# A change to a kernel

A Trainium2 kernel in raw Bass. Each change is traced through the code before it is run; then its result is given, and at the end why.

## The inputs

From the reference program:

~~~python
kernel_name = 'mk_decoder_preln_d2_seqx_r4_e1f229'
~~~

The reference program's inputs, by name, type and shape:

~~~text
x: float32 [8, 512, 256]
ctx_1024: float32 [8, 64, 256]
mask_Bx1xSxS2_bk1: bool [8, 1, 512, 64]
L0_attn_w_q: float32 [256, 1024]
L0_attn_w_k: float32 [256, 1024]
L0_attn_w_v: float32 [256, 1024]
L0_attn_w_proj: float32 [1024, 256]
L0_attn_b_proj: float32 [256]
L0_attn_ln_gamma: float32 [256]
L0_attn_ln_beta: float32 [256]
L0_xattn_Wq: float32 [256, 256]
L0_xattn_bq: float32 [256]
L0_xattn_Wk: float32 [256, 256]
L0_xattn_bk: float32 [256]
L0_xattn_Wv: float32 [256, 256]
L0_xattn_bv: float32 [256]
L0_ffn_W1: float32 [8, 1024, 256]
L0_ffn_b1: float32 [8, 1024]
L0_ffn_W2: float32 [8, 256, 1024]
L0_ffn_b2: float32 [8, 256]
L1_attn_gate_norm_w: float32 [256]
L1_attn_gate_in_norm_w: float32 [256]
L1_attn_gate_w: float32 [8, 256]
L1_attn_gp_norm_w: float32 [8, 256]
L1_attn_gp_w: float32 [8, 1024, 256]
L1_attn_dp_norm_w: float32 [8, 512]
L1_attn_dp_w: float32 [8, 256, 512]
L1_xattn_Wq: float32 [256, 256]
L1_xattn_bq: float32 [256]
L1_xattn_Wk: float32 [256, 256]
L1_xattn_bk: float32 [256]
L1_xattn_Wv: float32 [256, 256]
L1_xattn_bv: float32 [256]
L1_xattn_Wo: float32 [256, 256]
L1_xattn_bo: float32 [256]
L1_ffn_w1: float32 [1024, 256]
L1_ffn_b1: float32 [1024]
L1_ffn_w2: float32 [256, 1024]
L1_ffn_b2: float32 [256]
~~~

## The kernel

This version passes the check below. Parts that the changes do not touch are left out, as marked.

~~~python
from contextlib import ExitStack
import numpy as np
import concourse.bass as bass
from concourse import mybir
F32 = mybir.dt.float32
F16 = mybir.dt.float16
BF16 = mybir.dt.bfloat16
I32 = mybir.dt.int32
U32 = mybir.dt.uint32
U8 = mybir.dt.uint8
ALU = mybir.AluOpType
ACT = mybir.ActivationFunctionType
AX = mybir.AxisListType
RMAX = bass.bass_isa.ReduceOp.max
RADD = bass.bass_isa.ReduceOp.add
N_LAYERS = 6
P = 128
B, S, D = 8, 512, 256
TT = S // P
NT = B * TT
DC = D // P
SK = 64
# ... lines 23 to 27 left out
        self.X = self.sb("X", [P, NT + TT, D], F32)
        self.ident = self.sb("ident", [P, P], F32)
        self.ident16 = self.sb("ident16", [P, P], BF16)
        self.ones_row = self.sb("ones_row", [1, P], F32)
        self.ps = ctx.enter_context(nc.psum_tensor("ps", [P, 8, 512], F32))
# ... lines 33 to 38 left out
class LayerNorm:
# ... lines 40 to 44 left out
        self.half = core.sb(f"{tag}_half", [P, TT], F32, ctx)
        self.rstd = core.sb(f"{tag}_rstd", [P, TT], F32, ctx)
        self.tmp = core.sb(f"{tag}_tmp", [P, TT], F32, ctx)
    def statistics(self, dve, rows):
        nc = self.core.nc
        for t in range(TT):
            nc.vector.bn_stats(self.stats[:, t, :], rows(t))
        dve.drain()
        for t in range(TT):
            nc.vector.bn_aggr(self.mean_var[:, t, :], self.stats[:, t, :])
        dve.drain()
    def inverse_root(self, dve):
        nc = self.core.nc
        nc.vector.tensor_scalar(self.var[:], self.mean_var[:, :, 1], self.eps, None, ALU.add)
        dve.drain()
        rsqrt(nc, dve, self.rstd[:], self.var[:], self.half[:], self.tmp[:])
    def normalise(self, nc, t, out, row):
        return nc.vector.tensor_scalar(out, row, self.mean_var[:, t, 0:1], self.rstd[:, t:t + 1],
                                       ALU.subtract, ALU.mult)
# ... lines 64 to 76 left out
def load_block(core, x):
    nc = core.nc
    with ExitStack() as ctx:
        loaded = core.sem("stream_loaded")
        blank = core.sem("constants_blank")
        made = core.sem("constants_made")
        with nc.Block() as block:
# ... lines 84 to 96 left out
            def _(pool):
                nc.gpsimd.memset(core.ident[:], 0.0).then_inc(blank, 1)
                pool.wait_ge(blank, 1)
                nc.gpsimd.affine_select(out=core.ident[:], in_=core.ident[:], compare_op=ALU.not_equal, fill=1.0,
                                        base=0, pattern=[[-1, P]], channel_multiplier=1).then_inc(made, 1)
# ... lines 102 to 112 left out
def self_attention(core, w_q, w_k, w_v, w_proj, b_proj, gamma, beta):
    nc, X, ps, ident = core.nc, core.X, core.ps, core.ident
    H, HD = 16, 64
    HH = H * HD
    HC = HH // P
    KT = TT
    ROWS_UP, PROD_DOWN = 2.0 ** 8, 2.0 ** -16
    TOP_DOWN = 2.0 ** -15
    PROBS_UP = 8 * float(np.log(2.0))
    with ExitStack() as ctx:
# ... lines 123 to 126 left out
        wp = sb("wp", [P, HC, D])
        bias, gam, bet = (sb(n, [P, D]) for n in ("bias", "gam", "bet"))
        peak, peak_all = sb("peak", [P, 3]), sb("peak_all", [P, 3])
        power, up, down = sb("power", [P, 3], I32), sb("up", [P, 3], I32), sb("down", [P, 3], I32)
        s_scale, probs_up = sb("s_scale", [P, 1]), sb("probs_up", [P, 1])
        ln = LayerNorm(core, ctx, "a_ln", 1e-5)
        ln_y = LayerNorm(core, ctx, "a_lny", 1e-6)
# ... lines 134 to 136 left out
        qT, kT = sb("qT", [P, 2, HC, S], F16), sb("kT", [P, 2, HC, S], F16)
        v_hi = sb("v_hi", [P, KT, H, HD + 1], F16)
        v_lo = sb("v_lo", [P, KT, H, HD], F16)
        probs = sb("probs", [P, 2, KT, S])
        p_hi, p_lo = sb("p_hi", [P, 2, KT, S], F16), sb("p_lo", [P, 2, KT, S], F16)
        top = sb("top", [P, 3, TT])
        ident_down = sb("ident_down", [P, P])
        neg_up = sb("neg_up", [P, P], F16)
        diag = sb("diag", [P, 3, TT, P], F16)
        inv = sb("inv", [P, TT])
        o = sb("o", [P, TT, HH])
        oT = sb("oT", [P, 2, HC, P])
        w_in = [probs[:, 0].rearrange("p k q -> p (k q)"), probs[:, 1].rearrange("p k q -> p (k q)"),
                o[:, 0:2, :].rearrange("p t n -> p (t n)")]
        loaded = lasting("loaded")
        peaked, peaks_all, w_split = sem("peaked"), sem("peaks_all"), sem("w_split")
        xn_rows, xn_kept = sem("xn_rows"), sem("xn_kept")
        turned, xnT_hi, xnT_made = sem("turned"), sem("xnT_hi"), sem("xnT_made")
        proj_full, proj_hi, proj_made = sem("proj_full"), sem("proj_hi"), sem("proj_made")
        y_based = sem("y_based")
        max_full, max_taken, max_ready = sem("max_full"), sem("max_taken"), sem("max_ready")
        diag_ready = sem("diag_ready")
        st_full, st_taken, probs_ready, p_made = sem("st_full"), sem("st_taken"), sem("probs_ready"), sem("p_made")
        av_full, av_taken = sem("av_full"), sem("av_taken")
        oT_full, oT_full_dve, oT_act, oT_dve = sem("oT_full"), sem("oT_full_dve"), sem("oT_act"), sem("oT_dve")
        out_full, out_taken = sem("out_full"), sem("out_taken")
        z_ready = sem("z_ready")
        MAX0, ST0, AV, MISC = 0, 2, 6, 7
        GROUPS = 2 * HC + 2 * TT
        PARTS = ((0, 0), (0, 1), (1, 0))
        TURN_AT = (9, 11)
        with nc.Block() as block:
            @block.sync
            def _(sp):
                for dst, src in zip(w_in, (w_q, w_k, w_v)):
                    sp.dma_start(dst.rearrange("p (c n) -> p c n", n=HH), src.rearrange("(c p) n -> p c n", p=P)).then_inc(loaded, 16)
                sp.dma_start(wp[:], w_proj.rearrange("(c p) n -> p c n", p=P)).then_inc(loaded, 16)
# ... lines 174 to 200 stand in the diff
                                place = dict(start=(n == c == 0), stop=(n == len(PARTS) - 1 and c == DC - 1))
                                if g < 2 * HC:
                                    w = (wq, wk)[g % 2]
                                    last = nc.tensor.matmul(slot, w[:, i, c, (g // 2) * P:(g // 2 + 1) * P], xnT[:, j, c, :], **place)
                                else:
                                    t, half = divmod(g - 2 * HC, 2)
# ... lines 207 to 254 stand in the diff
                        pe.wait_ge(diag_ready, 1)
                        pe.sem_inc(diag_ready, -1)
                        key_scores(h, 0)
                        if h + 2 < H:
                            row_scores(h + 2, 1)
# ... lines 260 to 315 stand in the diff
                        slot = ps[:, ST0 + g % 4, :]
                        if g < 2 * HC:
                            dst = (qT, kT)[g % 2][:, 0, g // 2, :]
                        else:
                            t, half = divmod(g - 2 * HC, 2)
# ... lines 321 to 326 stand in the diff
                            act.sem_inc(st_full, -1)
                            scores = ps[:, ST0 + 2 * half:ST0 + 2 * half + 2, :]
                            part = slice(2 * half, 2 * half + 2)
                            nc.scalar.activation(p_hi[:, h % 2, part, :], scores, ACT.Exp, bias=probs_up[:], scale=s_scale[:])
# ... lines 331 to 343 stand in the diff
                    for t in tiles:
                        ln.normalise(nc, t, xn[:, t, :], X[:, b * TT + t, :])
                def rows_made():
                    dve.drain().then_inc(xn_rows, 1)
                    dve.drain().then_inc(xn_kept, 1)
                def turn_rest(c):
                    dve.wait_ge(xnT_hi, 1)
# ... lines 351 to 356 stand in the diff
                nc.vector.tensor_scalar(ident_down[:], ident[:], TOP_DOWN, None, ALU.mult)
                ln.statistics(dve, lambda t: X[:, t, :])
                ln.inverse_root(dve)
                normalise(0, range(TT))
                rows_made()
                dve.wait_ge(loaded, 16 * 7)
                for i in range(3):
                    nc.vector.tensor_reduce(peak[:, i:i + 1], w_in[i], AX.X, ALU.max, apply_absolute_value=True)
                dve.drain().then_inc(peaked, 1)
                for c in range(DC):
                    turn_rest(c)
                dve.wait_ge(peaks_all, 1)
                dve.sem_inc(peaks_all, -1)
                nc.vector.tensor_scalar(peak_all[:], peak_all[:], 2.0 ** -100, None, ALU.max)
                dve.drain()
                nc.vector.tensor_scalar(power[:], peak_all[:].bitcast(I32), 23, None, ALU.arith_shift_right)
                dve.drain()
                nc.vector.tensor_scalar(up[:], power[:], -1.0, 2.0 * 127 + 11, ALU.mult, ALU.add)
                nc.vector.tensor_scalar(down[:], power[:], -3.0, None, ALU.add)
                dve.drain()
                nc.vector.tensor_scalar(up[:], up[:], 23, None, ALU.logical_shift_left)
                nc.vector.tensor_scalar(down[:], down[:], 23, None, ALU.logical_shift_left)
                dve.drain()
                w_up, w_down = up[:].bitcast(F32), down[:].bitcast(F32)
                nc.vector.scalar_tensor_tensor(out=s_scale[:], in0=w_down[:, 0:1], scalar=HD ** -0.5, in1=w_down[:, 1:2],
                                               op0=ALU.mult, op1=ALU.mult)
                nc.vector.tensor_scalar(wp[:], wp[:], w_down[:, 2:3], None, ALU.mult)
                flat = lambda w, i: w[:, i].rearrange("p c n -> p (c n)")
                for i, w in enumerate((wq, wk, wv)):
                    nc.vector.tensor_scalar(flat(w, 0), w_in[i], w_up[:, i:i + 1], None, ALU.mult)
                dve.drain()
                for i, w in enumerate((wq, wk, wv)):
# ... lines 389 to 497 stand in the diff
                    seq = X[:, bass.ds(b * TT, TT), :]
                    nc.gpsimd.tensor_tensor(seq, seq, each(bet), ALU.add)
# ... lines 500 to 507 stand in the diff
        self.ln = LayerNorm(core, ctx, f"{tag}_ln", 1e-5)
        self.xn = core.sb(f"{tag}_xn", [P, TT, D], F32, ctx)
        self.xnT = core.sb(f"{tag}_xnT", [P, DC, S], F32, ctx)
        self.rows_made = core.sem(f"{tag}_rows_made", ctx)
        self.turned = core.sem(f"{tag}_turned", ctx)
        self.turned_out = core.sem(f"{tag}_turned_out", ctx)
    def rows(self, dve, b):
        ln, X = self.ln, self.core.X
        ln.statistics(dve, lambda t: X[:, b * TT + t, :])
        ln.inverse_root(dve)
        for t in range(TT):
            ln.normalise(self.core.nc, t, self.xn[:, t, :], X[:, b * TT + t, :])
        dve.drain().then_inc(self.rows_made, 1)
    def turn(self, pe):
        nc, ps = self.core.nc, self.core.ps
        pe.wait_ge(self.rows_made, 1)
        pe.sem_inc(self.rows_made, -1)
        for c in range(DC):
# ... lines 526 to 528 left out
            for t in range(TT):
                last = nc.tensor.transpose(ps[:, self.bank, t * P:(t + 1) * P],
                                           self.xn[:, t, c * P:(c + 1) * P], self.core.ident[:])
# ... lines 532 to 534 left out
    def turn_out(self, act):
        for c in range(DC):
            act.wait_ge(self.turned, 1)
            act.sem_inc(self.turned, -1)
            self.core.nc.scalar.activation(self.xnT[:, c, :], self.core.ps[:, self.bank, :],
                                           ACT.Copy).then_inc(self.turned_out, 1)
def cross_attention(core, context, w_q, b_q, w_k, b_k, w_v, b_v):
    nc, X, ps, ident = core.nc, core.X, core.ps, core.ident
    KEYS = B * SK
    CT = KEYS // P
    with ExitStack() as ctx:
# ... lines 546 to 550 left out
        peak, peak_all, step, per_step = (sb(n, [P, 3]) for n in ("peak", "peak_all", "step", "per_step"))
# ... lines 552 to 555 left out
        kT, wk_all = sb("kT", [P, DC, KEYS]), sb("wk_all", [P, DC, KEYS])
        bk_row = sb("bk_row", [1, KEYS])
        v = sb("v", [SK, B, D])
        top, sums, inv = (sb(n, [P, TT]) for n in ("top", "sums", "inv"))
        probs = sb("probs", [P, TT, SK])
        probsT = sb("probsT", [SK, S])
        loaded = lasting("loaded")
        peak_ready, peaks_all = sem("peak_ready"), sem("peaks_all")
        w_round, pre_full, pre_out, v_full, v_out = (sem(n) for n in ("w_round", "pre_full", "pre_out", "v_full", "v_out"))
        sc_full, less_top, exp_done, exp_pe = (sem(n) for n in ("sc_full", "less_top", "exp_done", "exp_pe"))
        pT_full, pT_out, out_full, out_done = (sem(n) for n in ("pT_full", "pT_out", "out_full", "out_done"))
        with nc.Block() as block:
            @block.sync
            def _(sp):
# ... lines 570 to 572 left out
                for dst, src in ((bq_col, b_q), (bk_col, b_k)):
                    for c in range(DC):
                        sp.dma_start(dst[:, c:c + 1], src[c * P:(c + 1) * P].unsqueeze(1)).then_inc(loaded, 16)
# ... lines 576 to 578 left out
            def _(pool):
                pool.wait_ge(peak_ready, 1)
                pool.sem_inc(peak_ready, -1)
                nc.gpsimd.partition_all_reduce(peak_all[:], peak[:], P, RMAX).then_inc(peaks_all, 1)
            @block.vector
            def _(dve):
# ... lines 585 to 589 left out
                dve.wait_ge(peaks_all, 1)
                dve.sem_inc(peaks_all, -1)
# ... lines 592 to 605 left out
                with dve.Fori(0, B) as b:
# ... lines 607 to 611 left out
                    nc.vector.tensor_tensor(probs[:], scores, top[:].unsqueeze(2).broadcast_to([P, TT, SK]),
                                            ALU.subtract).then_inc(less_top, 1)
# ... lines 614 to 620 left out
                    for t in range(TT):
                        dve.wait_ge(out_full, 1)
                        dve.sem_inc(out_full, -1)
# ... lines 624 to 628 left out
            def _(pe):
# ... lines 630 to 672 left out
                with pe.Fori(0, B) as b:
# ... lines 674 to 689 left out
                    for t in range(TT):
                        nc.tensor.matmul(ps[:, 2 + t, 0:D], probsT[:, t * P:(t + 1) * P], v[:, b, :],
                                         start=True, stop=True).then_inc(out_full, 1)
# ... lines 693 to 695 left out
            def _(act):
                act.wait_ge(loaded, 16 * 9)
                for c in range(DC):
                    act.wait_ge(pre_full, 1)
                    act.sem_inc(pre_full, -1)
                    nc.scalar.activation(cT[:, c, :], ps[:, c, :], ACT.Copy).then_inc(pre_out, 1)
# ... lines 702 to 704 left out
                nc.scalar.activation(wqT[:].rearrange("p c n -> p (c n)"), ps[:, 2, :], ACT.Copy).then_inc(pre_out, 1)
                for m in range(DC):
                    act.wait_ge(pre_full, 1)
                    act.sem_inc(pre_full, -1)
                    nc.scalar.activation(kT[:, m, :], ps[:, 3 + m, :], ACT.Identity, bias=bk_col[:, m:m + 1]).then_inc(pre_out, 1)
                for m in range(DC):
                    act.wait_ge(pre_full, 1)
                    act.sem_inc(pre_full, -1)
                    nc.scalar.activation(wk_all[:, m, :], ps[:, m, :], ACT.Copy).then_inc(pre_out, 1)
                act.wait_ge(pre_full, 1)
                act.sem_inc(pre_full, -1)
                nc.scalar.activation(bk_row[:], ps[0:1, 2, :], ACT.Copy).then_inc(pre_out, 1)
                with act.Fori(0, B) as b:
                    act.wait_ge(less_top, 1)
                    act.sem_inc(less_top, -1)
                    nc.scalar.activation(probs[:], probs[:], ACT.Exp, scale=D ** -0.5).then_inc(exp_done, 1)
# ... lines 721 to 724 left out
                    nc.scalar.activation(probsT[:], ps[0:SK, 1, :], ACT.Copy).then_inc(pT_out, 1)
def linear_pair(core, w_1, b_1, w_2, b_2):
    nc, X, ps, ident = core.nc, core.X, core.ps, core.ident
    F = 1024
    FC = F // P
    with ExitStack() as ctx:
# ... lines 731 to 745 left out
        out_full, out_done = sem("out_full"), sem("out_done")
        with nc.Block() as block:
            @block.sync
            def _(sp):
                sp.dma_start(b1_rows[:], b_1.rearrange("g (c p) -> (g c) p", p=P)).then_inc(b_loaded, 16)
                sp.dma_start(b2_row[:], b_2.unsqueeze(0)).then_inc(b_loaded, 16)
# ... lines 752 to 763 left out
            def _(pe):
                pe.wait_ge(b_loaded, 32)
                nc.tensor.transpose(ps[:, 0, 0:B * FC], b1_rows[:], ident[0:B * FC, 0:B * FC]).then_inc(b1_full, 1)
# ... lines 767 to 769 left out
                with pe.Fori(0, B // 2) as pair:
                    for j in range(2):
# ... lines 772 to 798 left out
                        for t in range(TT):
# ... lines 800 to 802 left out
                            nc.tensor.matmul(ps[:, t, 0:D], core.ones_row[:], bias[:], start=False,
                                             stop=True).then_inc(out_full, 1)
# ... lines 805 to 809 left out
            def _(act):
                ahead.turn_out(act)
                with act.Fori(0, B // 2) as pair:
                    for j in range(2):
                        for i in range(2):
                            act.wait_ge(w2T_full, 1)
                            act.sem_inc(w2T_full, -1)
                            nc.scalar.activation(w2T[:, 2 * i:2 * i + 2, :].rearrange("p c h -> p (c h)"), ps[:, i, :],
                                                 ACT.Copy).then_inc(w2T_act, 1)
                        for m in range(DC):
                            act.wait_ge(wT_full, 1)
                            act.sem_inc(wT_full, -1)
                            nc.scalar.activation(wT[:, m, :], ps[:, 4 + m, 0:D], ACT.Copy).then_inc(wT_out, 1)
# ... lines 823 to 849 left out
def quantise_rows(nc, dve, rows, peak, step, per_step, out, scale_tile):
    nc.vector.tensor_reduce(peak, rows, AX.X, ALU.max, apply_absolute_value=True)
# ... lines 852 to 859 left out
    for t in range(TT):
        part, factor = scale_tile(t)
# ... lines 862 to 864 left out
def experts(core, gate_norm, gate_in_norm, gate_w, up_norm, up_w, down_norm, down_w):
    nc, X, ps, ident, ident16 = core.nc, core.X, core.ps, core.ident, core.ident16
    E, I, K = 8, 512, 2
# ... lines 868 to 872 left out
    OC, IC = O // P, I // P
# ... lines 874 to 876 left out
    with ExitStack() as outer:
        slot = core.sb("m_slot", [P, K, NT], U32, outer)
        share = core.sb("m_share", [P, K, NT], F32, outer)
        with ExitStack() as ctx:
# ... lines 881 to 888 left out
            value, half, tmp, rstd = (sb(n, [P, NT]) for n in ("value", "half", "tmp", "rstd"))
# ... lines 890 to 901 left out
            top, sums, ones_col = sb("top", [P, NT]), sb("sums", [P, NT]), sb("ones_col", [P, NT])
            before = sb("before", [P, NT, E])
# ... lines 904 to 1364 left out
def masked_attention(core, context, mask, w_q, b_q, w_k, b_k, w_v, b_v, w_o, b_o):
    nc, X, ps, ident = core.nc, core.X, core.ps, core.ident
    H = 16
    HD = D // H
    HPC = P // HD
    KEYS = B * SK
    CT = KEYS // P
    PC = H * SK // P
    with ExitStack() as ctx:
# ... lines 1374 to 1384 left out
        kT = sb("kT", [P, DC, KEYS])
        k_blocks = sb("k_blocks", [P, DC, HPC, KEYS])
        v_blocks = sb("v_blocks", [P, B, D])
        qT = sb("qT", [P, DC, S])
        s = sb("s", [P, 2, H, SK])
        top, sums, inv = sb("top", [P, 2, H]), sb("sums", [P, H]), sb("inv", [P, H])
        pT = sb("pT", [P, PC, P])
        o, oT = sb("o", [P, D]), sb("oT", [P, DC, P])
        loaded, made = lasting("loaded"), sem("made")
# ... lines 1394 to 1397 left out
        pT_full, pT_out, av_full, o_made = (sem(n) for n in ("pT_full", "pT_out", "av_full", "o_made"))
        oT_full, oT_out, out_full, out_done = (sem(n) for n in ("oT_full", "oT_out", "out_full", "out_done"))
        SC, PT, AV, OT, OUT = 0, 2, 4, 5, 6
# ... lines 1401 to 1598 left out
    nc, X, ps, ident, ident16 = core.nc, core.X, core.ps, core.ident, core.ident16
# ... lines 1600 to 1607 left out
        ln = LayerNorm(core, ctx, "q_ln", 1e-5)
# ... lines 1609 to 1626 left out
        loaded = lasting("loaded")
# ... lines 1628 to 1630 left out
        rows_made, rows_used, xT_done = sem("rows_made"), sem("rows_used"), sem("xT_done")
# ... lines 1632 to 1636 left out
        h_full, z_made, h8_made, z_used, out_full, out_taken = (sem(n) for n in ("h_full", "z_made", "h8_made", "z_used", "out_full", "out_taken"))
# ... lines 1638 to 1891 left out
~~~

## The check

Each version is built for the chip and then run in the instruction-level simulator with its race detector on. The run must end, and the outputs must be finite and agree with the reference within bounds. A version can fail by a data race, a semaphore race, a deadlock, NaN or inf, wrong values, a read of memory that it has not written, or a refusal by the build. The simulator fills memory that was never written with NaN and refuses most reads of bytes that still belong to an earlier tile. The race detector takes semaphore waits and drains, with what follows from them, as order. Queue order serves between TensorE's matmuls and transposes, except in the row-tile case below; on another engine it does not order a compute instruction's write after an earlier compute instruction's read, whatever the distance. It also counts as data races, when nothing orders them, two engines on one PSUM bank and 32-partition quadrant, reads included; two matmuls from different row tiles of one tiling mode into one bank and quadrant; and two Pool instructions in which different Q7 cores both read or both write the same 16 partitions, the cores being counted from each operand's start partition. A wait on an engine's compute instruction covers its earlier compute instructions. Most reads of SBUF or PSUM bytes last written under another tensor's name are refused, padding included.

## Change 1, to the kernel above

~~~diff
--- before.py
+++ after.py
@@ -174,27 +174,88 @@
                 for dst, src in ((bias, b_proj), (gam, gamma), (bet, beta)):
                     sp.dma_start(dst[:], row_of(src)).then_inc(loaded, 16)
                 sp.wait_ge(loaded, 16 * 7)
+            TURN_HEADS = {6: 0, 8: 1, 10: 2, 12: 3}
+            PROJECT = {8: 0, 10: 1, 12: 2, 14: 3}
+            ADD_Y = {9: 0, 11: 1, 13: 2, 15: 3}
+            FIRST_MAXIMA = {16: (0, 0), 18: (0, 1), 20: (1, 0), 22: (1, 1)}
             @block.tensor
             def _(pe):
                 def turn_rows(c):
                     for t in range(TT):
                         last = nc.tensor.transpose(ps[:, MISC, t * P:(t + 1) * P], xn[:, t, c * P:(c + 1) * P], ident[:])
                     last.then_inc(turned, 1)
-                pe.wait_ge(xn_rows, 1)
-                pe.sem_inc(xn_rows, -1)
-                turn_rows(0)
-                pe.wait_ge(xnT_made, 1)
-                pe.sem_inc(xnT_made, -1)
-                turn_rows(1)
-                pe.wait_ge(w_split, 1)
-                pe.sem_inc(w_split, -1)
-                with pe.Fori(0, B) as b:
+                def row_scores(h, half):
+                    r, c = (h % 2) * HD, h // 2
+                    if h or half:
+                        pe.wait_ge(max_taken, 1)
+                        pe.sem_inc(max_taken, -1)
+                    for i in range(2):
+                        t = 2 * half + i
+                        last = nc.tensor.matmul(ps[:, MAX0 + i, :], qT[r:r + HD, 0, c, t * P:(t + 1) * P],
+                                                kT[r:r + HD, 0, c, :], start=True, stop=True)
+                    last.then_inc(max_full, 1)
+                def key_scores(h, half):
+                    r, c = (h % 2) * HD, h // 2
+                    if h:
+                        pe.wait_ge(st_taken, 1)
+                        pe.sem_inc(st_taken, -1)
+                    for k in (2 * half, 2 * half + 1):
+                        for n, (i, j) in enumerate(PARTS):
+                            nc.tensor.matmul(ps[:, ST0 + k, :], kT[r:r + HD, i, c, k * P:(k + 1) * P], qT[r:r + HD, j, c, :],
+                                             start=(n == 0), stop=False)
+                        last = nc.tensor.matmul(ps[:, ST0 + k, :], neg_up[:],
+                                                diag[:, h % 3].rearrange("p t q -> p (t q)"), start=False, stop=True)
+                    last.then_inc(st_full, 1)
+                def values(h):
+                    pe.wait_ge(p_made, 2)
+                    pe.sem_inc(p_made, -2)
+                    if h:
+                        pe.wait_ge(av_taken, 1)
+                        pe.sem_inc(av_taken, -1)
+                    for t in range(TT):
+                        at = t * (HD + 1)
+                        for k in range(KT):
+                            hi, lo = (part[:, h % 2, k, t * P:(t + 1) * P] for part in (p_hi, p_lo))
+                            nc.tensor.matmul(ps[:, AV, at:at + HD + 1], hi, v_hi[:, k, h, :], start=(k == 0), stop=False)
+                            nc.tensor.matmul(ps[:, AV, at:at + HD], hi, v_lo[:, k, h, :], start=False, stop=False)
+                            last = nc.tensor.matmul(ps[:, AV, at:at + HD + 1], lo, v_hi[:, k, h, :], start=False,
+                                                    stop=(k == KT - 1))
+                    last.then_inc(av_full, 1)
+                def turn_heads(t):
+                    if t:
+                        pe.wait_ge(oT_act, 1)
+                        pe.sem_inc(oT_act, -1)
+                        pe.wait_ge(oT_dve, 1)
+                        pe.sem_inc(oT_dve, -1)
+                    for c in range(HC):
+                        last = nc.tensor.transpose(ps[:, MAX0 + c // 4, (c % 4) * P:(c % 4 + 1) * P],
+                                                   o[:, t, c * P:(c + 1) * P], ident[:])
+                        if c == 3:
+                            last.then_inc(oT_full, 1)
+                    last.then_inc(oT_full_dve, 1)
+                def project(t):
+                    if t == TT - 1:
+                        pe.wait_ge(oT_act, 1)
+                        pe.sem_inc(oT_act, -1)
+                        pe.wait_ge(oT_dve, 1)
+                        pe.sem_inc(oT_dve, -1)
+                    if t >= 2:
+                        pe.wait_ge(out_taken, 1)
+                        pe.sem_inc(out_taken, -1)
+                    for c in range(HC):
+                        last = nc.tensor.matmul(ps[:, AV + t % 2, 0:D], oT[:, t % 2, c, :], wp[:, c, :],
+                                                start=(c == 0), stop=(c == HC - 1))
+                    last.then_inc(out_full, 1)
+                def products(finish):
                     pe.wait_ge(xnT_made, 1)
                     pe.sem_inc(xnT_made, -1)
                     for g in range(GROUPS):
                         if g >= 4:
                             pe.wait_ge(proj_made, 1)
                             pe.sem_inc(proj_made, -1)
+                        elif g % 2 == 0 and finish:
+                            pe.wait_ge(st_taken, 1)
+                            pe.sem_inc(st_taken, -1)
                         slot = ps[:, ST0 + g % 4, :]
                         for n, (i, j) in enumerate(PARTS):
                             for c in range(DC):
@@ -207,48 +268,24 @@
                                     last = nc.tensor.matmul(slot, xnT[:, i, c, t * P:(t + 1) * P],
                                                             wv[:, j, c, half * 512:(half + 1) * 512], **place)
                         last.then_inc(proj_full, 1)
+                        if finish and g == 3:
+                            values(H - 1)
+                            pe.wait_ge(max_taken, 1)
+                            pe.sem_inc(max_taken, -1)
+                            pe.wait_ge(av_taken, 1)
+                            pe.sem_inc(av_taken, -1)
+                        if finish and g in TURN_HEADS:
+                            turn_heads(TURN_HEADS[g])
+                        if finish and g in PROJECT:
+                            project(PROJECT[g])
+                        if g in FIRST_MAXIMA:
+                            row_scores(*FIRST_MAXIMA[g])
                     pe.wait_ge(proj_made, 4)
                     pe.sem_inc(proj_made, -4)
-                    def row_scores(h, half):
-                        r, c = (h % 2) * HD, h // 2
-                        if h or half:
-                            pe.wait_ge(max_taken, 1)
-                            pe.sem_inc(max_taken, -1)
-                        for i in range(2):
-                            t = 2 * half + i
-                            last = nc.tensor.matmul(ps[:, MAX0 + i, :], qT[r:r + HD, 0, c, t * P:(t + 1) * P],
-                                                    kT[r:r + HD, 0, c, :], start=True, stop=True)
-                        last.then_inc(max_full, 1)
-                    def key_scores(h, half):
-                        r, c = (h % 2) * HD, h // 2
-                        if h:
-                            pe.wait_ge(st_taken, 1)
-                            pe.sem_inc(st_taken, -1)
-                        for k in (2 * half, 2 * half + 1):
-                            for n, (i, j) in enumerate(PARTS):
-                                nc.tensor.matmul(ps[:, ST0 + k, :], kT[r:r + HD, i, c, k * P:(k + 1) * P], qT[r:r + HD, j, c, :],
-                                                 start=(n == 0), stop=False)
-                            last = nc.tensor.matmul(ps[:, ST0 + k, :], neg_up[:],
-                                                    diag[:, h % 3].rearrange("p t q -> p (t q)"), start=False, stop=True)
-                        last.then_inc(st_full, 1)
-                    def values(h):
-                        pe.wait_ge(p_made, 2)
-                        pe.sem_inc(p_made, -2)
-                        if h:
-                            pe.wait_ge(av_taken, 1)
-                            pe.sem_inc(av_taken, -1)
-                        for t in range(TT):
-                            at = t * (HD + 1)
-                            for k in range(KT):
-                                hi, lo = (part[:, h % 2, k, t * P:(t + 1) * P] for part in (p_hi, p_lo))
-                                nc.tensor.matmul(ps[:, AV, at:at + HD + 1], hi, v_hi[:, k, h, :], start=(k == 0), stop=False)
-                                nc.tensor.matmul(ps[:, AV, at:at + HD], hi, v_lo[:, k, h, :], start=False, stop=False)
-                                last = nc.tensor.matmul(ps[:, AV, at:at + HD + 1], lo, v_hi[:, k, h, :], start=False,
-                                                        stop=(k == KT - 1))
-                        last.then_inc(av_full, 1)
-                    for h in range(2):
-                        row_scores(h, 0)
-                        row_scores(h, 1)
+                    if finish:
+                        pe.wait_ge(out_taken, 2)
+                        pe.sem_inc(out_taken, -2)
+                def heads(more):
                     for h in range(H):
                         if h + 2 < H:
                             row_scores(h + 2, 0)
@@ -260,56 +297,53 @@
                         key_scores(h, 1)
                         if h:
                             values(h - 1)
-                        if h == TURN_AT[0]:
+                        if more and h == TURN_AT[0]:
                             pe.wait_ge(xn_rows, 1)
                             pe.sem_inc(xn_rows, -1)
                             turn_rows(0)
-                        if h == TURN_AT[1]:
+                        if more and h == TURN_AT[1]:
                             pe.wait_ge(xnT_made, 1)
                             pe.sem_inc(xnT_made, -1)
                             turn_rows(1)
-                    pe.wait_ge(st_taken, 2)
-                    pe.sem_inc(st_taken, -2)
-                    values(H - 1)
-                    pe.wait_ge(max_taken, 1)
-                    pe.sem_inc(max_taken, -1)
-                    pe.wait_ge(av_taken, 1)
-                    pe.sem_inc(av_taken, -1)
-                    def turn_heads(t):
-                        for c in range(HC):
-                            last = nc.tensor.transpose(ps[:, MAX0 + c // 4, (c % 4) * P:(c % 4 + 1) * P],
-                                                       o[:, t, c * P:(c + 1) * P], ident[:])
-                            if c == 3:
-                                last.then_inc(oT_full, 1)
-                        last.then_inc(oT_full_dve, 1)
-                    turn_heads(0)
-                    for t in range(TT):
-                        pe.wait_ge(oT_act, 1)
-                        pe.sem_inc(oT_act, -1)
-                        pe.wait_ge(oT_dve, 1)
-                        pe.sem_inc(oT_dve, -1)
-                        if t + 1 < TT:
-                            turn_heads(t + 1)
-                        if t >= 2:
-                            pe.wait_ge(out_taken, 1)
-                            pe.sem_inc(out_taken, -1)
-                        for c in range(HC):
-                            last = nc.tensor.matmul(ps[:, AV + t % 2, 0:D], oT[:, t % 2, c, :], wp[:, c, :],
-                                                    start=(c == 0), stop=(c == HC - 1))
-                        last.then_inc(out_full, 1)
-                    pe.wait_ge(out_taken, 2)
-                    pe.sem_inc(out_taken, -2)
+                pe.wait_ge(xn_rows, 1)
+                pe.sem_inc(xn_rows, -1)
+                turn_rows(0)
                 pe.wait_ge(xnT_made, 1)
                 pe.sem_inc(xnT_made, -1)
+                turn_rows(1)
+                pe.wait_ge(w_split, 1)
+                pe.sem_inc(w_split, -1)
+                products(finish=False)
+                with pe.Fori(0, B - 1) as b:
+                    heads(more=True)
+                    products(finish=True)
+                heads(more=False)
+                pe.wait_ge(st_taken, 2)
+                pe.sem_inc(st_taken, -2)
+                values(H - 1)
+                pe.wait_ge(max_taken, 1)
+                pe.sem_inc(max_taken, -1)
+                pe.wait_ge(av_taken, 1)
+                pe.sem_inc(av_taken, -1)
+                for t in range(TT):
+                    turn_heads(t)
+                    if t:
+                        project(t - 1)
+                project(TT - 1)
+                pe.wait_ge(out_taken, 2)
+                pe.sem_inc(out_taken, -2)
             @block.scalar
             def _(act):
                 def turn_out(c):
                     act.wait_ge(turned, 1)
                     act.sem_inc(turned, -1)
                     nc.scalar.activation(xnT[:, 0, c, :], ps[:, MISC, :], ACT.Copy, scale=ROWS_UP).then_inc(xnT_hi, 1)
-                for c in range(DC):
-                    turn_out(c)
-                with act.Fori(0, B) as b:
+                def copy_heads(t):
+                    act.wait_ge(oT_full, 1)
+                    act.sem_inc(oT_full, -1)
+                    nc.scalar.activation(oT[:, t % 2, 0:4, :], ps[:, MAX0, :].rearrange("p (c q) -> p c q", q=P),
+                                         ACT.Copy).then_inc(oT_act, 1)
+                def products(finish):
                     for g in range(GROUPS):
                         act.wait_ge(proj_full, 1)
                         act.sem_inc(proj_full, -1)
@@ -321,6 +355,9 @@
                             dst = v_hi[:, t, half * 8:(half + 1) * 8, 0:HD]
                             slot = slot.rearrange("p (h d) -> p h d", d=HD)
                         nc.scalar.activation(dst, slot, ACT.Copy, scale=PROD_DOWN).then_inc(proj_hi, 1)
+                        if finish and g in TURN_HEADS:
+                            copy_heads(TURN_HEADS[g])
+                def heads(more):
                     for h in range(H):
                         for half in range(2):
                             act.wait_ge(st_full, 1)
@@ -331,13 +368,17 @@
                             nc.scalar.activation(probs[:, h % 2, part, :], scores, ACT.Exp, bias=probs_up[:],
                                                  scale=s_scale[:]).then_inc(st_taken, 1)
                             act.drain().then_inc(probs_ready, 1)
-                        if h in TURN_AT:
+                        if more and h in TURN_AT:
                             turn_out(TURN_AT.index(h))
-                    for t in range(TT):
-                        act.wait_ge(oT_full, 1)
-                        act.sem_inc(oT_full, -1)
-                        nc.scalar.activation(oT[:, t % 2, 0:4, :], ps[:, MAX0, :].rearrange("p (c q) -> p c q", q=P),
-                                             ACT.Copy).then_inc(oT_act, 1)
+                for c in range(DC):
+                    turn_out(c)
+                products(finish=False)
+                with act.Fori(0, B - 1) as b:
+                    heads(more=True)
+                    products(finish=True)
+                heads(more=False)
+                for t in range(TT):
+                    copy_heads(t)
             @block.vector
             def _(dve):
                 def normalise(b, tiles):
@@ -351,6 +392,99 @@
                     dve.sem_inc(xnT_hi, -1)
                     nc.vector.scalar_tensor_tensor(out=xnT[:, 1, c, :], in0=ps[:, MISC, :], scalar=ROWS_UP, in1=xnT[:, 0, c, :],
                                                    op0=ALU.mult, op1=ALU.subtract).then_inc(xnT_made, 1)
+                def row_max(h, half):
+                    dve.wait_ge(max_full, 1)
+                    dve.sem_inc(max_full, -1)
+                    nc.vector.tensor_reduce(top[:, h % 3, 2 * half:2 * half + 2], ps[:, MAX0:MAX0 + 2, :],
+                                            AX.X, ALU.max).then_inc(max_taken, 1)
+                    if half:
+                        dve.drain().then_inc(max_ready, 1)
+                def rest(h, half):
+                    dve.wait_ge(probs_ready, 1)
+                    dve.sem_inc(probs_ready, -1)
+                    part = slice(2 * half, 2 * half + 2)
+                    nc.vector.tensor_tensor(p_lo[:, h % 2, part, :], probs[:, h % 2, part, :], p_hi[:, h % 2, part, :],
+                                            ALU.subtract).then_inc(p_made, 1)
+                def divide(h):
+                    dve.wait_ge(av_full, 1)
+                    dve.sem_inc(av_full, -1)
+                    sums = ps[:, AV, 0:TT * (HD + 1)].rearrange("p (t d) -> p t d", d=HD + 1)
+                    nc.vector.reciprocal(inv[:], sums[:, :, HD])
+                    dve.drain()
+                    nc.vector.tensor_tensor(o[:, :, h * HD:(h + 1) * HD], sums[:, :, 0:HD],
+                                            inv[:].unsqueeze(2).broadcast_to([P, TT, HD]), ALU.mult).then_inc(av_taken, 1)
+                def copy_heads(t):
+                    dve.wait_ge(oT_full_dve, 1)
+                    dve.sem_inc(oT_full_dve, -1)
+                    nc.vector.tensor_copy(oT[:, t % 2, 4:8, :],
+                                          ps[:, MAX0 + 1, :].rearrange("p (c q) -> p c q", q=P)).then_inc(oT_dve, 1)
+                def add_y(t):
+                    dve.wait_ge(out_full, 1)
+                    dve.sem_inc(out_full, -1)
+                    nc.vector.tensor_tensor(y[:, t, :], ps[:, AV + t % 2, 0:D], y[:, t, :], ALU.add).then_inc(out_taken, 1)
+                def normalise_y():
+                    for t in range(TT):
+                        ln_y.normalise(nc, t, y[:, t, :], y[:, t, :])
+                    dve.drain().then_inc(z_ready, 1)
+                def products(finish):
+                    for g in range(GROUPS):
+                        if finish and g == 0:
+                            rest(H - 1, 0)
+                        dve.wait_ge(proj_hi, 1)
+                        dve.sem_inc(proj_hi, -1)
+                        slot = ps[:, ST0 + g % 4, :]
+                        if g < 2 * HC:
+                            hi, lo = ((qT, kT)[g % 2][:, i, g // 2, :] for i in range(2))
+                        else:
+                            t, half = divmod(g - 2 * HC, 2)
+                            place = slice(half * 8, (half + 1) * 8)
+                            hi, lo = v_hi[:, t, place, 0:HD], v_lo[:, t, place, :]
+                            slot = slot.rearrange("p (h d) -> p h d", d=HD)
+                        nc.vector.scalar_tensor_tensor(out=lo, in0=slot, scalar=PROD_DOWN, in1=hi, op0=ALU.mult,
+                                                       op1=ALU.subtract).then_inc(proj_made, 1)
+                        if finish and g == 0:
+                            rest(H - 1, 1)
+                            divide(H - 2)
+                        if finish and g == 4:
+                            divide(H - 1)
+                        if finish and g in TURN_HEADS:
+                            copy_heads(TURN_HEADS[g])
+                        if finish and g in ADD_Y:
+                            add_y(ADD_Y[g])
+                        if finish and g == 16:
+                            dve.drain()
+                            ln_y.statistics(dve, lambda t: y[:, t, :])
+                        if finish and g == 18:
+                            ln_y.inverse_root(dve)
+                        if finish and g == 20:
+                            normalise_y()
+                        if g - 1 in FIRST_MAXIMA:
+                            row_max(*FIRST_MAXIMA[g - 1])
+                def heads(b, more):
+                    for h in range(H):
+                        if h >= 1:
+                            rest(h - 1, 0)
+                        if h + 2 < H:
+                            row_max(h + 2, 0)
+                        if h >= 1:
+                            rest(h - 1, 1)
+                        if h >= 2:
+                            divide(h - 2)
+                        if h + 2 < H:
+                            row_max(h + 2, 1)
+                        if more and h == 3:
+                            ln.statistics(dve, lambda t: X[:, (b + 1) * TT + t, :])
+                        if more and h == 4:
+                            ln.inverse_root(dve)
+                        if more and h == 5:
+                            dve.wait_ge(y_based, 1)
+                            dve.sem_inc(y_based, -1)
+                            normalise(b + 1, range(2))
+                        if more and h == 6:
+                            normalise(b + 1, range(2, TT))
+                            rows_made()
+                        if more and h - 1 in TURN_AT:
+                            turn_rest(TURN_AT.index(h - 1))
                 nc.vector.memset(v_hi[:, :, :, HD:HD + 1], 1.0)
                 nc.vector.memset(probs_up[:], PROBS_UP)
                 nc.vector.memset(neg_up[:], -1.0 / TOP_DOWN)
@@ -389,109 +523,41 @@
                     nc.vector.scalar_tensor_tensor(out=flat(w, 1), in0=w_in[i], scalar=w_up[:, i:i + 1], in1=flat(w, 0),
                                                    op0=ALU.mult, op1=ALU.subtract)
                 dve.drain().then_inc(w_split, 1)
-                with dve.Fori(0, B) as b:
-                    for g in range(GROUPS):
-                        dve.wait_ge(proj_hi, 1)
-                        dve.sem_inc(proj_hi, -1)
-                        slot = ps[:, ST0 + g % 4, :]
-                        if g < 2 * HC:
-                            hi, lo = ((qT, kT)[g % 2][:, i, g // 2, :] for i in range(2))
-                        else:
-                            t, half = divmod(g - 2 * HC, 2)
-                            heads = slice(half * 8, (half + 1) * 8)
-                            hi, lo = v_hi[:, t, heads, 0:HD], v_lo[:, t, heads, :]
-                            slot = slot.rearrange("p (h d) -> p h d", d=HD)
-                        nc.vector.scalar_tensor_tensor(out=lo, in0=slot, scalar=PROD_DOWN, in1=hi, op0=ALU.mult,
-                                                       op1=ALU.subtract).then_inc(proj_made, 1)
-                    def row_max(h, half):
-                        dve.wait_ge(max_full, 1)
-                        dve.sem_inc(max_full, -1)
-                        nc.vector.tensor_reduce(top[:, h % 3, 2 * half:2 * half + 2], ps[:, MAX0:MAX0 + 2, :],
-                                                AX.X, ALU.max).then_inc(max_taken, 1)
-                    def rest(h, half):
-                        dve.wait_ge(probs_ready, 1)
-                        dve.sem_inc(probs_ready, -1)
-                        part = slice(2 * half, 2 * half + 2)
-                        nc.vector.tensor_tensor(p_lo[:, h % 2, part, :], probs[:, h % 2, part, :], p_hi[:, h % 2, part, :],
-                                                ALU.subtract).then_inc(p_made, 1)
-                    def divide(h):
-                        dve.wait_ge(av_full, 1)
-                        dve.sem_inc(av_full, -1)
-                        sums = ps[:, AV, 0:TT * (HD + 1)].rearrange("p (t d) -> p t d", d=HD + 1)
-                        nc.vector.reciprocal(inv[:], sums[:, :, HD])
-                        dve.drain()
-                        nc.vector.tensor_tensor(o[:, :, h * HD:(h + 1) * HD], sums[:, :, 0:HD],
-                                                inv[:].unsqueeze(2).broadcast_to([P, TT, HD]), ALU.mult).then_inc(av_taken, 1)
-                    for h in range(2):
-                        row_max(h, 0)
-                        row_max(h, 1)
-                        dve.drain().then_inc(max_ready, 1)
-                    for h in range(H):
-                        if h >= 1:
-                            rest(h - 1, 0)
-                        if h + 2 < H:
-                            row_max(h + 2, 0)
-                        if h >= 1:
-                            rest(h - 1, 1)
-                        if h >= 2:
-                            divide(h - 2)
-                        if h + 2 < H:
-                            row_max(h + 2, 1)
-                            dve.drain().then_inc(max_ready, 1)
-                        if h == 3:
-                            ln.statistics(dve, lambda t: X[:, (b + 1) * TT + t, :])
-                        if h == 4:
-                            ln.inverse_root(dve)
-                        if h == 5:
-                            dve.wait_ge(y_based, 1)
-                            dve.sem_inc(y_based, -1)
-                            normalise(b + 1, range(2))
-                        if h == 6:
-                            normalise(b + 1, range(2, TT))
-                            rows_made()
-                        if h in TURN_AT:
-                            turn_rest(TURN_AT.index(h))
-                    rest(H - 1, 0)
-                    rest(H - 1, 1)
-                    divide(H - 2)
-                    divide(H - 1)
-                    for t in range(TT):
-                        dve.wait_ge(oT_full_dve, 1)
-                        dve.sem_inc(oT_full_dve, -1)
-                        nc.vector.tensor_copy(oT[:, t % 2, 4:8, :],
-                                              ps[:, MAX0 + 1, :].rearrange("p (c q) -> p c q", q=P)).then_inc(oT_dve, 1)
-                        if t:
-                            dve.wait_ge(out_full, 1)
-                            dve.sem_inc(out_full, -1)
-                            nc.vector.tensor_tensor(y[:, t - 1, :], ps[:, AV + (t - 1) % 2, 0:D], y[:, t - 1, :],
-                                                    ALU.add).then_inc(out_taken, 1)
-                    dve.wait_ge(out_full, 1)
-                    dve.sem_inc(out_full, -1)
-                    nc.vector.tensor_tensor(y[:, TT - 1, :], ps[:, AV + (TT - 1) % 2, 0:D], y[:, TT - 1, :],
-                                            ALU.add).then_inc(out_taken, 1)
-                    dve.drain()
-                    ln_y.statistics(dve, lambda t: y[:, t, :])
-                    ln_y.inverse_root(dve)
-                    for t in range(TT):
-                        ln_y.normalise(nc, t, y[:, t, :], y[:, t, :])
-                    dve.drain().then_inc(z_ready, 1)
+                products(finish=False)
+                with dve.Fori(0, B - 1) as b:
+                    heads(b, more=True)
+                    products(finish=True)
+                heads(B - 1, more=False)
+                dve.wait_ge(y_based, 1)
+                dve.sem_inc(y_based, -1)
+                rest(H - 1, 0)
+                rest(H - 1, 1)
+                divide(H - 2)
+                divide(H - 1)
+                for t in range(TT):
+                    copy_heads(t)
+                    if t:
+                        add_y(t - 1)
+                add_y(TT - 1)
+                dve.drain()
+                ln_y.statistics(dve, lambda t: y[:, t, :])
+                ln_y.inverse_root(dve)
+                normalise_y()
             @block.gpsimd
             def _(pool):
-                pool.wait_ge(loaded, 16 * 7)
-                pool.wait_ge(peaked, 1)
-                pool.sem_inc(peaked, -1)
-                nc.gpsimd.partition_all_reduce(peak_all[:], peak[:], P, RMAX).then_inc(peaks_all, 1)
                 each = lambda vec: vec[:].unsqueeze(1).broadcast_to([P, TT, D])
-                with pool.Fori(0, B) as b:
+                def base():
                     pool.wait_ge(xn_kept, 1)
                     pool.sem_inc(xn_kept, -1)
                     nc.gpsimd.tensor_tensor(y[:], xn[:], each(bias), ALU.add).then_inc(y_based, 1)
-                    for h in range(H):
+                def diagonals(hs):
+                    for h in hs:
                         pool.wait_ge(max_ready, 1)
                         pool.sem_inc(max_ready, -1)
                         nc.gpsimd.tensor_tensor(diag[:, h % 3], ident_down[:].unsqueeze(1).broadcast_to([P, TT, P]),
                                                 top[:, h % 3].unsqueeze(2).broadcast_to([P, TT, P]),
                                                 ALU.mult).then_inc(diag_ready, 1)
+                def finish(b):
                     pool.wait_ge(z_ready, 1)
                     pool.sem_inc(z_ready, -1)
                     nc.gpsimd.tensor_tensor(y[:], y[:], each(gam), ALU.mult)
@@ -500,8 +566,19 @@
                     pool.drain()
                     nc.gpsimd.tensor_tensor(seq, seq, y[:], ALU.add)
                     pool.drain()
-                pool.wait_ge(xn_kept, 1)
-                pool.sem_inc(xn_kept, -1)
+                pool.wait_ge(loaded, 16 * 7)
+                pool.wait_ge(peaked, 1)
+                pool.sem_inc(peaked, -1)
+                nc.gpsimd.partition_all_reduce(peak_all[:], peak[:], P, RMAX).then_inc(peaks_all, 1)
+                base()
+                diagonals(range(3))
+                with pool.Fori(0, B - 1) as b:
+                    diagonals(range(3, H))
+                    diagonals(range(3))
+                    finish(b)
+                    base()
+                diagonals(range(3, H))
+                finish(B - 1)
 class LookAhead:
     def __init__(self, core, ctx, tag, bank):
         self.core, self.bank = core, bank
~~~

### Trace

1. The diff, in order.
 - Sync/PE: tables `TURN_HEADS`, `PROJECT`, `ADD_Y`, `FIRST_MAXIMA` are added. The PE helpers are hoisted. `products(finish)` (banks 2..5; `proj_full`, `proj_made`, `st_taken`) gains the previous batch's last `values`, head transposes (banks 0, 1), projection (banks 6, 7) and first maxima (banks 0, 1).
 - PE `heads(more)` holds the head loop. `Fori(0, B - 1)` runs heads then products; a tail finishes the last batch.
 - ACT: `copy_heads`, `products`, `heads`, in the same rotation.
 - DVE: `row_max` gains its drain and `max_ready`. `rest`, `divide`, `copy_heads`, `add_y` and `normalise_y` are spread through `products(finish)`. `turn_rest` moves to `h - 1 in TURN_AT`.
 - DVE main: the same rotation with a tail.
 - Pool: `base`, `diagonals`, `finish`, rotated; the `xn_kept` wait at the end goes.

2. Constants. H = 16, HD = 64, HH = 1024, HC = 8, TT = 4, DC = 2, so GROUPS = 2*8 + 2*4 = 24. Every table key is below 24. Banks: MAX0 = 0, 1; ST0 = 2..5; AV = 6; MISC = 7.

3. `products(finish=False)`. PE waits one `xnT_made`, then sends g = 0..3 unguarded, then waits one `proj_made` per g >= 4: 20 waits, plus `wait_ge(proj_made, 4)`, makes 24 against 24 DVE increments. ACT does 24 `proj_hi` increments and DVE 24 waits. Nothing is left over on `proj_full`, `proj_hi` or `proj_made`.

4. Can the first maxima stall? At g = 16 PE runs `row_scores(0, 0)` with no wait. At g = 18 `row_scores(0, 1)` waits `max_taken`, which DVE gives at g = 17 (`g - 1 in FIRST_MAXIMA`) after proj_hi 17. PE has issued g = 17 before blocking, so that arrives. g = 20 is served by DVE g = 19, and g = 22 by g = 21. DVE g = 23 gives the fourth, which `row_scores(2, 0)` consumes. The chunk read is c = 0, made by g = 0, 1; at g = 16 PE has taken 13 `proj_made`, covering g up to 12. This closes.

5. `heads(more=True)`, first trip. Pool has run `base()` and can run the first two of `diagonals(range(3))`; the third waits for `row_max(2, 1)`. For h = 0 PE runs `row_scores(2, 0)`, waits `diag_ready`, then `key_scores(0, 0)`, `row_scores(2, 1)`, `key_scores(0, 1)`. DVE h = 0 does `row_max(2, 0)` and `row_max(2, 1)`. For h = 7: DVE does rest(6, 0), row_max(9, 0), rest(6, 1), divide(5), row_max(9, 1). PE needs st_taken for head 6, given by ACT alone, then p_made 2 and av_taken from divide(5) for values(6). These arrive in order.

6. Does moving `turn_rest` block PE's h = 11? PE there waits `xnT_made`, after `turn_rows(0)` at h = 9. ACT answers `turned` after its head 9, which needs only key_scores(9). DVE runs `turn_rest(0)` at the end of h = 10, needing row scores 12 and av_full of head 8, both sent by PE by h = 10. It arrives. `turn_rest(1)` at DVE h = 12 follows ACT's head 11. The second `xnT_made` stays for the next `products`. PE's WAR on xnT is covered because `turned` follows all earlier products' matmuls. This closes.

7. Balances leaving the first head loop. st_taken: 32 increments, 30 waits (h >= 1, two each), so 2 remain, matched by `elif g % 2 == 0 and finish` at g = 0 and g = 2. Those guard banks 2, 3 and 4, 5 respectively, the same split as the two halves of key_scores(15). p_made: rest(0..14) is done and values(0..14) consumed it. av_taken: divide(0..13) give 14, values(1..14) take 14, so the count is 0. max_taken: row_max(15, 1) leaves 1.

8. DVE enters `products(finish=True)`. At g = 0 it runs `rest(H - 1, 0)`, waits `proj_hi` (PE and ACT can supply g = 0), does its subtraction, then `rest(H - 1, 1)` and `divide(H - 2)`. values(14) was issued at PE h = 15, so av_full is there. av_taken becomes 1 and p_made reaches 2. DVE then does g = 1, 2, 3.

9. PE at `if finish and g == 3:`. Four groups are sent, so proj_full has been given 4 times. `values(H - 1)` waits p_made 2, then, as h = 15, takes av_taken 1, which is divide(14)'s. Its matmuls raise `av_full`. Then comes `pe.wait_ge(max_taken, 1)`, met by row_max(15, 1). Then `pe.wait_ge(av_taken, 1)`: the count is 0, so it needs divide(15).

10. Who supplies divide(15)? On DVE it stands under `if finish and g == 4: divide(H - 1)`. This comes after that same trip's `dve.wait_ge(proj_hi, 1)` and subtraction. Is the fifth proj_hi of this pass available while PE waits?
 - ACT gives proj_hi for g = 4 only after `act.wait_ge(proj_full, 1)` for g = 4.
 - PE gives proj_full for g = 4 only after the matmuls of g = 4, which stand after the g == 3 block in its program.
 - PE executes the wait in program order, and the group-4 matmuls are issued after it. The Trainium skill's PSUM page says MATMULs start and complete in program order.
 The cycle is PE wait av_taken, DVE divide(15), DVE wait proj_hi(4), ACT wait proj_full(4), PE g = 4.

11. Could a surplus break the cycle? A spare proj_hi would let DVE reach divide(15): step 3 shows 24 against 24, and the rotated pass has 4 against 4 at that point. A spare av_taken would let PE go: step 7 shows zero, and only `divide` increments it in the printed lines. ACT adds nothing between g = 3 and g = 4, since its first `copy_heads` is at g = 6. Pool is parked in `diagonals(range(3))` on `max_ready`, which PE's g = 16 would start. No engine can move.

12. Does anything fail earlier on the way? probs[h % 2] and p_hi are rewritten by ACT for head h after st_full from key_scores(h); PE has by then taken p_made for head h - 2, so DVE's reads are ordered. `top[:, h % 3]` for h = 3 is rewritten after row_scores(3), which follows PE's diag_ready for head 0, hence Pool's read. `y` is written by Pool before y_based, which DVE waits at h = 5; add_y is not reached. Bank 6 is written by values(15) only after divide(14)'s av_taken. Banks 2..5 at g = 0..3 follow st_taken. No earlier fault shows.

13. The rest, briefly. PE's projection after g = 8 uses oT slots and takes 2 `out_taken` inside and 2 at the end, against 4 add_y, so it balances. `TURN_HEADS` g = 6 would follow the blocked wait. The tail runs `divide(H - 2)` and `divide(H - 1)` back to back with no projection group between, so it has no such cycle. Neither place is reached.

14. Forecast: the cycle of step 10 holds on every schedule. It is met in the first loop trip, at group 3 of the interleaved products, before any output. The kernel stops there: a deadlock.

Verdict before the run: it deadlocks (chance of passing: 3 in 100).

### Result

The version deadlocked.

~~~text
DeadlockException: Deadlock detected!
simulate(): machine quiescent with 5 timeline(s) still parked — deadlock:
  Core 0: DVE waits for ACT, ACT waits for PE, PE waits for DVE.
  The program has branches, so an instruction said to be still to come may never run.
  Core 0: DVE is stuck at I-4349 (EventSemaphore, just before kernel.py:443): a_proj_hi (Sem113) is 0 and must be >= 1. ACT I-3557 (Activation, kernel.py:357) adds 1 on each pass of its loop, and ACT is stuck in that loop at I-3568; 23 more instructions would add to it.
  Core 0: ACT is stuck at I-3568 (EventSemaphore, just before kernel.py:357): a_proj_full (Sem112) is 0 and must be >= 1. PE I-1581 (Matmult, kernel.py:265) adds 1 on each pass of its loop, and PE is stuck in that loop at I-1657; 23 more instructions would add to it.
  Core 0: PE is stuck at I-1657 (EventSemaphore, just before kernel.py:265): a_av_taken (Sem125) is 0 and must be >= 1. DVE I-4017 (TensorTensor, kernel.py:414) adds 1 on each pass of its loop, and DVE is stuck in that loop at I-4349; 31 more instructions would add to it.
  Core 0: SP is stuck at I-4984 (EventSemaphore, just before kernel.py:648): barrier_Pool_Activation_PE_DVE_SP_release (Sem97) is 0 and must be >= 1. PL I-4987 (EventSemaphore, just before kernel.py:659) would add 4, but comes 52 instructions after I-4898, where PL is stuck; 8 more instructions would add to it.
  ... the rest is left out
~~~

## Trying a fix

Step 10's cycle: PE I-1657 wants `a_av_taken` (Sem125), DVE I-4349 `a_proj_hi` (Sem113), ACT I-3568 `a_proj_full` (Sem112), all 0. PE must issue group 4 before awaiting `divide(H - 1)`; guarding both waits with `g == 5` still precedes `turn_heads(0)` and preserves the overlap better than an earlier divide.

~~~diff
--- before.py
+++ after.py
@@ -271,4 +271,5 @@
                         if finish and g == 3:
                             values(H - 1)
+                        if finish and g == 5:
                             pe.wait_ge(max_taken, 1)
                             pe.sem_inc(max_taken, -1)
~~~

Groups 4 and 5 need only `proj_made` from groups 0 and 1, so DVE receives `proj_hi` for group 4, divides head 15 and meets PE's wait at group 5. Counts stay equal, and `o` and banks 0 and 1 remain guarded before group 6. Later interleaving, the rotated Pool order and `y_based` balance on recount; a second fault in code the run never reached is the main risk. Chance of passing: 86 in 100.

The patched version passed the check.

The pass confirms that the cycle is gone and that no second fault shows in the simulator; the patched version was not run on a chip. The patch cures the fault: PE now issues groups 4 and 5 before the two waits. The waits also hold back group 6, which does not need them, as well as `turn_heads(0)`, which does. The `max_taken` wait moves with the `av_taken` wait although it took no part in the ring; it still precedes the transposes into banks 0 and 1. The word "must" in the plan is too strong: by the printed code, `divide(H - 1)` moved to DVE's trip `g == 3` would break the cycle as well, since `values(H - 1)` is issued before PE's wait. No run compared the overlap of the two.

## Why change 1 failed

The rule comes from the code's own waits and counts: a counted wait is met only if its increment does not depend on work that the waiting engine issues later. Before the change `divide(H - 1)` followed `divide(H - 2)` directly, with no projection group between, so its own wait was only for `values(H - 1)`. A chip would hang too: the Trainium skill's hang page lists an unsatisfiable set of semaphore waits as a cause.

The trace in hindsight. The forecast was right. Step 10 decided it, with steps 7 and 9 supplying the count of zero on `av_taken`. No deciding step rested on left-out lines.

To carry over. When a tail is interleaved into another loop on several engines, check for each wait that the increment it needs is not placed after a trip whose input the waiting engine has still to issue.
